# A change to a kernel

A Trainium2 kernel in raw Bass. Each change is traced through the code before it is run; then its result is given, and at the end why.

## The inputs

The reference program's inputs, by name, type and shape:

~~~text
x: float32 [1024, 128]
src: int32 [32768]
dst: int32 [32768]
edge_attr_64: float32 [32768, 64]
L0_gnn_mW1: float32 [320, 256]
L0_gnn_mb1: float32 [256]
L0_gnn_mW2: float32 [256, 256]
L0_gnn_mb2: float32 [256]
L0_gnn_mW3: float32 [256, 128]
L0_gnn_mb3: float32 [128]
L0_gnn_uW1: float32 [384, 256]
L0_gnn_ub1: float32 [256]
L0_gnn_uW2: float32 [256, 256]
L0_gnn_ub2: float32 [256]
L0_gnn_uW3: float32 [256, 128]
L0_gnn_ub3: float32 [128]
L1_gnn_W: float32 [128, 128]
L1_gnn_b: float32 [128]
~~~

## The kernel

This version passes the check below. Parts that the changes do not touch are left out, as marked.

~~~python
from contextlib import ExitStack
import concourse.bass as bass
from concourse import mybir
P = 128
ALU = mybir.AluOpType
ACT = mybir.ActivationFunctionType
F32 = mybir.dt.float32
F32R = mybir.dt.float32r
BF16 = mybir.dt.bfloat16
F16 = mybir.dt.float16
I32 = mybir.dt.int32
AX_X = mybir.AxisListType.X
LN_EPS = 1e-5
def gnn_preln_kernel(nc, x, src_cols, dst_cols, edge_attr_t, mW1, mb1, mW2, mb2_cols, mW3, mb3,
                     uW1, ub1_cols, uW2, ub2_cols, uW3, ub3, gcn_W, gcn_b, out):
    N, D = x.shape
    TILES = src_cols.shape[1]
    ED = edge_attr_t.shape[0]
    H = mW2.shape[0]
    NC = N // P
    KH = H // P
    GT = 4
    GE = GT * P
    GROUPS = TILES // GT
    HB = 512
    GB = 3
    NH = N // HB
    HC = NC // NH
    halves_by_m = [(n, m) for n in range(NH) for m in range(KH)]
    VT = 6
    NW = 64
    WD = N // NW
    WK = WD * NC
    PAIRS = NW // 2
    PD = 2 * WD
    PK = 2 * WK
    MORE = NW * TILES
    WARM = 12
    PAD = 2 * VT
    CAP = 4096
    PIECES = NC * NC
    HOT = 4
    PAIR_ATT = 32
    DR, DN, DP = 3, 342, 344
    IN_ROWS = (0, 2)
    DT = GT - 1
    assert D == P and 2 * ED == P and H == 2 * P and GROUPS % 2 == 0
    table_a = nc.dram_tensor("table_a", [N, H], F32).ap()
    table_b = nc.dram_tensor("table_b", [N, H], F32).ap()
    with ExitStack() as ctx:
        def sb(name, shape, dt=F32):
            return ctx.enter_context(nc.sbuf_tensor(name, shape, dt))
        def sem(name):
            return ctx.enter_context(nc.semaphore(name))
        bank = [ctx.enter_context(nc.psum_tensor(f"bank{i}", [P, HB], F32)) for i in range(8)]
# ... lines 56 to 65 left out
        x_sb = sb("x_sb", [P, NC, D])
# ... lines 67 to 79 left out
        ub3_all = sb("ub3_all", [P, D])
# ... lines 81 to 83 left out
        ident = sb("ident", [P, P])
# ... lines 85 to 91 left out
        root = sb("root", [P, 2, NC])
# ... lines 93 to 124 left out
        oh_low = sb("oh_low", [P, HOT, VT, P], BF16)
        oh_key = sb("oh_key", [P, HOT, VT, WK], BF16)
        ct_sb = sb("ct_sb", [P, NC, N])
        into_part = sb("into_part", [P, N])
        from_part = sb("from_part", [P, PAIRS, NC])
        deg_out = sb("deg_out", [P, NC])
        deg_in = sb("deg_in", [P, NC])
        cnt = sb("cnt", [P, NC])
        cb3 = sb("cb3", [P, NC, D])
        passes_f = sb("passes_f", [1, 2])
        passes_i = sb("passes_i", [1, 2], I32)
        zero_r = sb("zero_r", [1, P], F32R)
        mark = sb("mark", [1, 1])
# ... lines 138 to 152 left out
        ct_all = ct_sb[:, :, :].rearrange("p c n -> p (c n)")
# ... lines 154 to 156 left out
        xb_sb = x_sb
# ... lines 158 to 164 left out
        got = rows_sb[:, :].rearrange("p (b t s n) -> p b t s n", b=GB, t=GT, s=2)
# ... lines 166 to 175 left out
        ld_w = sem("ld_w")
        consts_pool = sem("consts_pool")
# ... lines 178 to 187 left out
        xb_ready = sem("xb_ready")
# ... lines 189 to 206 left out
        w_psum = sem("w_psum")
        w_out = sem("w_out")
# ... lines 209 to 212 left out
        ct_zero = sem("ct_zero")
        into_ready = sem("into_ready")
# ... lines 215 to 217 left out
        ga_done = [[sem(f"ga_done{b}_{j}") for j in range(GT)] for b in range(GB)]
        gb_done = [[sem(f"gb_done{b}_{j}") for j in range(GT)] for b in range(GB)]
        pair_added = sem("pair_added")
# ... lines 221 to 245 left out
        x1_ready = sem("x1_ready")
        var2_ready = sem("var2_ready")
        std2_ready = sem("std2_ready")
        h2n_ready = sem("h2n_ready")
        passes_ready = sem("passes_ready")
        zero_ready = sem("zero_ready")
        self_added = sem("self_added")
        ct_pass = sem("ct_pass")
        agg_pass = sem("agg_pass")
        h_part_hi = sem("h_part_hi")
        h_part_lo = sem("h_part_lo")
        agg_ready = sem("agg_ready")
        xw_psum = sem("xw_psum")
# ... lines 259 to 263 left out
        def exists(g):
            return not isinstance(g, int) or 0 <= g < GROUPS
        def wait(engine, semaphore, value):
            if not isinstance(value, int) or value > 0:
                engine.wait_ge(semaphore, value)
        FILL = 2
        def made_in(g):
            if g < FILL:
                return [2 * (g + 1), 2 * (g + 1) + 1]
            return [w for w in (g + 2 + FILL,) if w < NW]
        def counted_in(g):
            if 0 <= g <= FILL:
                return [2 * g, 2 * g + 1]
            return [w for w in (g + 1 + FILL,) if FILL < g and w < NW]
        def summed_in(g):
            pairs = [p for p in range(PAIRS) if 2 * p + 1 in counted_in(g - 1)]
            return pairs[0] if pairs else None
        LAST_SUM = NW - 1 - FILL
        FIRST = -2
        def is_first(g):
            return isinstance(g, int) and g == 0
        def run_groups(engine, group, start, after=None):
            for g in range(start, GROUPS + 1):
                group(g, g % 2, g // 2)
                if after and g in after:
                    after[g]()
        @block.sync
        def _(sp):
            for n in range(NH):
                sp.dma_start(x_sb[:, n * HC:(n + 1) * HC, :],
                             x[n * HB:(n + 1) * HB, :].rearrange("(c p) d -> p c d", p=P)).then_inc(ld_x[n], 16)
            sp.dma_start(w1_sb[:, :, :], mW1[0:2 * D, :].rearrange("(k p) n -> p k n", p=P)).then_inc(ld_w1, 16)
            sp.dma_start(u1_sb[:, :, :], uW1.rearrange("(k p) n -> p k n", p=P)).then_inc(ld_u, 16)
            sp.dma_start(w2_sb[:, :, :], mW2.rearrange("(k p) n -> p k n", p=P)).then_inc(ld_u, 16)
            sp.dma_start(dst_i, dst_cols).then_inc(ld_idx, 16)
            sp.dma_start(src_i, src_cols).then_inc(ld_idx, 16)
            sp.dma_start(b1_all[:, :], mb1.partition_broadcast(P)).then_inc(ld_b1, 16)
            loads = [
                (w1e_sb[0:ED, :], mW1[2 * D:2 * D + ED, :]),
                (w1e_sb[ED:P, :], mW1[2 * D:2 * D + ED, :]),
                (ub1_sb[:, :], ub1_cols),
                (b2_sb[:, :], mb2_cols),
                (w3_sb[:, :, :], mW3.rearrange("(k p) n -> p k n", p=P)),
                (b3_all[:, :], mb3.partition_broadcast(P)),
                (u2_sb[:, :, :], uW2.rearrange("(k p) n -> p k n", p=P)),
                (ub2_sb[:, :], ub2_cols),
                (u3_sb[:, :, :], uW3.rearrange("(k p) n -> p k n", p=P)),
                (ub3_all[:, :], ub3.partition_broadcast(P)),
                (gw_sb[:, :], gcn_W),
                (gb_all[:, :], gcn_b.partition_broadcast(P)),
            ]
            for to, frm in loads:
                sp.dma_start(to, frm).then_inc(ld_w, 16)
            def load_edges(g, b):
                cols = edge_attr_t[:, bass.ds(g * GE, GE)]
                sp.dma_start(e_raw[0:ED, b, :], cols).then_inc(e_loaded[b], 16)
                sp.dma_start(e_raw[ED:P, b, :], cols).then_inc(e_loaded[b], 16)
            load_edges(0, 0)
            load_edges(1, 1)
            for pair in range(NC // 2):
                sp.wait_ge(tab_a_ready, pair + 1)
                rows = slice(2 * pair * P, 2 * (pair + 1) * P)
                sp.dma_start(table_a[rows, :].rearrange("(c p) n -> p c n", p=P),
                             tab_sb[:, 2 * pair:2 * pair + 2, 0, :]).then_inc(tab_a_stored, 16)
            for pair in range(NC // 2):
                sp.wait_ge(tab_b_ready, pair + 1)
                rows = slice(2 * pair * P, 2 * (pair + 1) * P)
                sp.dma_start(table_b[rows, :].rearrange("(c p) n -> p c n", p=P),
                             tab_sb[:, 2 * pair:2 * pair + 2, 1, :]).then_inc(tab_b_stored, 16)
            for i in range(GROUPS // 2 - 1):
                for b in range(2):
                    sp.wait_ge(e_lo_ready, 2 * i + b + 1)
                    load_edges(2 * i + b + 2, b)
            for pair in range(NC // 2):
                sp.wait_ge(out_ready, pair + 1)
                rows = slice(2 * pair * P, 2 * (pair + 1) * P)
                sp.dma_start(out[rows, :].rearrange("(c p) d -> p c d", p=P),
                             o_sb[:, 2 * pair:2 * pair + 2, :]).then_inc(stored, 16)
            sp.wait_ge(stored, 16 * NC // 2)
        @block.gpsimd
        def _(pool):
            steps = [0]
            def step(ins):
                steps[0] += 1
                ins.then_inc(pool_step, 1)
                pool.wait_ge(pool_step, steps[0])
# ... lines 350 to 375 left out
            nc.gpsimd.tensor_tensor(w2_lo[:, :, :], w2_sb[:, :, :], w2_hi[:, :, :].bitcast(F32),
                                    ALU.subtract).then_inc(w_lo_ready, 1)
            pool.wait_ge(ld_idx, 32)
            pool.wait_ge(tab_a_stored, 16 * NC // 2)
            def gather_a(g, t):
                b, tile = g % GB, g * GT + t
                nc.gpsimd.indirect_dma_start(
                    got[:, b, t, 0, :], None, table_a,
                    bass.IndirectOffsetOnAxis(ap=ends_i[:, 0, tile:tile + 1], axis=0),
                ).then_inc(ga_done[b][t], 16)
            def gather_b(g, t):
                b, tile = g % GB, g * GT + t
                nc.gpsimd.indirect_dma_start(
                    got[:, b, t, 1, :], None, table_b,
                    bass.IndirectOffsetOnAxis(ap=ends_i[:, 1, tile:tile + 1], axis=0),
                ).then_inc(gb_done[b][t], 16)
            for t in range(GT):
                gather_a(0, t)
            pool.wait_ge(tab_b_stored, 16 * NC // 2)
            for t in range(GT):
                gather_b(0, t)
            for g in range(1, GROUPS):
                if g == 2:
                    pool.wait_ge(uh_psum, KH * NH)
                if g >= GB:
                    pool.wait_ge(z1t_psum, KH * (g - GB + 1))
                for t in range(GT):
                    gather_a(g, t)
                    gather_b(g, t)
            pool.wait_ge(ld_w, 16 * 12)
            nc.gpsimd.tensor_tensor(xb_sb[:, :, :], x_sb[:, :, :],
                                    ub3_all[:, :].unsqueeze(1).broadcast_to([P, NC, D]), ALU.add).then_inc(xb_ready, 1)
            pool.wait_ge(into_ready, 1)
            diagonal = ct_all[:, 0:(NC - 1) * (N + P)].rearrange("p (s n) -> p s n", n=N + P)[:, :, 0:P]
            nc.gpsimd.tensor_tensor(diagonal, diagonal, ident[:, :].unsqueeze(1).broadcast_to([P, NC - 1, P]), ALU.add)
            diagonal = ct_all[:, (NC - 1) * (N + P):NC * N]
            nc.gpsimd.tensor_tensor(diagonal, diagonal, ident[:, :], ALU.add).then_inc(self_added, 1)
        @block.tensor
        def _(pe):
            pe.wait_ge(consts_pool, 7)
            def turn_ends():
                pe.wait_ge(ends_ready, 1)
                for half in range(2):
                    mm = nc.tensor.transpose(bank[6][:, half * P:(half + 1) * P], dst_f[:, half * P:(half + 1) * P], ident[:, :])
                mm.then_inc(ends_turned, 1)
            def spread_ends():
                pe.wait_ge(end_mm_ready, 1)
                for which in range(2):
                    for half in range(2):
                        col = end_mm[:, half, which:which + 1].broadcast_to([P, NW])
                        mm = nc.tensor.matmul(bank[7][0:NW, (2 * which + half) * P:(2 * which + half + 1) * P], col,
                                              ident[:, :], start=(which == 0 and half == 0), stop=True,
                                              skip_group_check=True)
                mm.then_inc(end_mm_psum, 1)
            def turn_starts():
                pe.wait_ge(lo_ready, 1)
                nc.tensor.matmul(bank[6][0:1, 0:NW], lo_c[:, :], ident[0:NW, 0:NW], start=True, stop=True,
                                 skip_group_check=True)
                nc.tensor.matmul(bank[6][0:1, NW:2 * NW], more_c[:, :], upto[:, :], start=False, stop=True,
                                 skip_group_check=True).then_inc(lo_psum, 1)
            def keep_busy(times):
                for _ in range(times):
                    nc.tensor.matmul(bank[5][:, 0:P], ident[:, :], ident[:, :], start=True, stop=True)
# ... lines 439 to 489 left out
            def first_layer(g, b, n, k):
# ... lines 491 to 498 left out
                for t in range(GT):
                    if k == 0 and t % 2 == 0:
                        pe.wait_ge(pair_added, 2 * g + (t // 2 + 1))
                    mm = nc.tensor.matmul(z1t_bank[k][:, t * P:(t + 1) * P], got[:, g % GB, t, 0, part], ident[:, :],
                                          start=False, stop=True, is_transpose=True, skip_group_check=True)
                mm.then_inc(z1t_psum, 1)
            def second_layer(g, b, m):
                if m == 0:
                    pe.wait_ge(h1_lo_ready, 2 * g + 2)
                wait(pe, h2_ready, 2 * g + m - 1)
                parts = [(w, a, k) for w, a in ((w2_hi, h1_hi), (w2_lo, h1_hi), (w2_hi, h1_lo)) for k in range(KH)]
                for n, (w, a, k) in enumerate(parts):
                    mm = nc.tensor.matmul(z2_bank[m][:, :], w[:, k, m * P:(m + 1) * P], a[:, b, k, :],
                                          start=(n == 0), stop=(n == len(parts) - 1))
                mm.then_inc(z2_psum, 1)
            def messages(g):
                pe.wait_ge(h2_ready, 2 * g + 2)
                wait(pe, m_lo_ready, g)
                for t in range(GT):
                    for k in range(KH):
                        mm = nc.tensor.matmul(msg_bank[:, t * D:(t + 1) * D], h2_sb[:, k, t * P:(t + 1) * P],
                                              w3_sb[:, k, :], start=(t == 0 and k == 0), stop=(k == KH - 1),
                                              skip_group_check=True)
                mm.then_inc(m_psum, 1)
            def wait_incidence(g, t):
                if t < DT:
                    pe.wait_ge(inc_ready, DT * g + (t + 1))
                else:
                    pe.wait_ge(last_inc_ready, g + 1)
            def scatter(g, b, t):
                if t == 0:
                    pe.wait_ge(m_lo_ready, g + 1)
                wait_incidence(g, t)
                for part in (m_hi, m_lo):
                    for n in range(NH):
                        mm = nc.tensor.matmul(acc_bank[n][:, :], part[:, b, t, :], inc[:, t, n * HB:(n + 1) * HB],
                                              start=(is_first(g) and t == 0 and part is m_hi), stop=False,
                                              skip_group_check=True)
                mm.then_inc(scattered, 1)
            def count_window(w):
                pe.wait_ge(w_hot, w + 1)
                if w % 2 == 0:
                    wait(pe, w_out, w // 2 - 1)
                at = (w // 2) % 2 * PK + w % 2 * WK
                for j in range(VT):
                    mm = nc.tensor.matmul(bank[2][:, at:at + WK], oh_low[:, w % HOT, j, :], oh_key[:, w % HOT, j, :],
                                          start=(j == 0), stop=(j == VT - 1), skip_group_check=True)
                mm.then_inc(w_psum, 1)
            def more_windows():
                visits = pe.value_load(rows_i[0:1, 2 * NW - 1:2 * NW], min_val=1, max_val=MORE)
                with pe.Fori(0, visits) as v:
                    pe.wait_ge(more_hot, v + 1)
                    nc.tensor.matmul(bank[2][:, 0:WK], oh_low[:, 0, 0, :], oh_key[:, 0, 0, :],
                                     start=True, stop=True, skip_group_check=True).then_inc(more_psum, 1)
            def count_ends():
                pe.wait_ge(into_ready, 1)
                for c in range(NC):
                    mm = nc.tensor.matmul(bank[2][:, HB // 2 + HC * 4 + c:HB // 2 + HC * 4 + c + 1], into_part[:, c * P:(c + 1) * P], ones_col[:, :],
                                          start=(c == 0), stop=True, skip_group_check=True)
                mm.then_inc(into_psum, 1)
            def add_bias_of_sums():
                pe.wait_ge(cb3_ready, 1)
                for c in range(NC):
                    nc.tensor.matmul(acc_bank[c // 4][:, (c % 4) * P:(c % 4 + 1) * P], cb3[:, c, :], ident[:, :],
                                     start=False, stop=False, is_transpose=True, skip_group_check=True)
            def last_scatter(g, b):
                pe.wait_ge(m_lo_ready, g + 1)
                for n in range(NH):
                    for t in range(GT):
                        if n == 0:
                            wait_incidence(g, t)
                        for part in (m_hi, m_lo):
                            mm = nc.tensor.matmul(acc_bank[n][:, :], part[:, b, t, :], inc[:, t, n * HB:(n + 1) * HB],
                                                  start=False, stop=(t == GT - 1 and part is m_lo),
                                                  skip_group_check=True)
                    mm.then_inc(sums_ready, 1)
# ... lines 575 to 611 left out
            def update_second(n, m):
                if m == 0:
                    pe.wait_ge(u1_ready, KH * (n + 1))
                for kk in range(KH):
                    mm = nc.tensor.matmul(u2_bank[n][m][:, :], u2_sb[:, kk, m * P:(m + 1) * P],
                                          uh_sb[:, kk, n * HB:(n + 1) * HB], start=(kk == 0), stop=(kk == KH - 1))
                mm.then_inc(u2_psum, 1)
            def update_third(n):
                pe.wait_ge(u2_ready, KH * (n + 1))
                for c in range(n * HC, (n + 1) * HC):
                    for kk in range(KH):
                        mm = nc.tensor.matmul(u3_bank[n][:, (c % HC) * D:(c % HC + 1) * D],
                                              u_a[:, kk, c * P:(c + 1) * P], u3_sb[:, kk, :],
                                              start=(kk == 0 and c % HC == 0), stop=(kk == KH - 1), skip_group_check=True)
                mm.then_inc(u3_psum, 1)
# ... lines 627 to 632 left out
            def times_w(n):
                pe.wait_ge(agg_ready, n + 1)
                for c in range(n * HC, (n + 1) * HC):
                    mm = nc.tensor.matmul(xw_bank[c // 2][:, (c % 2) * D:(c % 2 + 1) * D], agg_sb[:, c * P:(c + 1) * P],
                                          gw_sb[:, :], start=(c % 2 == 0), stop=True, skip_group_check=True)
                    if c % 2:
                        mm.then_inc(xw_psum, 1)
# ... lines 640 to 661 left out
        def _(act):
# ... lines 663 to 670 left out
            nc.scalar.activation(u_node[:, 1, :], u1_sb[:, 2, :], ACT.Copy, scale=-1.0).then_inc(u_node_ready, 1)
            nc.scalar.copy(w2_hi[:, :, :], w2_sb[:, :, :]).then_inc(w_hi_ready, 1)
            for n in range(NH):
                act.wait_ge(ht_psum, n + 1)
                nc.scalar.activation(h_hi[:, n * HB:(n + 1) * HB], bank[n][:, :], ACT.Relu).then_inc(h_hi_ready, 1)
            for pair in range(NC // 2):
                act.wait_ge(tab_psum, pair + 1)
                nc.scalar.copy(tab_sb[:, 2 * pair:2 * pair + 2, 0, :],
                               tab_bank[pair][:, :].rearrange("p (c n) -> p c n", c=2)).then_inc(tab_a_ready, 1)
            def clear_counts(chunks):
                for c in chunks:
                    nc.scalar.activation(ct_sb[:, c, :], iota_h[:, 0:N], ACT.Copy, scale=0.0).then_inc(ct_zero, 1)
            act.wait_ge(dve_step, 2)
            clear_counts(range(0, NC - 2))
            def relu_first(g, b, k):
                act.wait_ge(z1t_psum, KH * g + k + 1)
                wait(act, z2_psum, 2 * g - 2)
                nc.scalar.activation(h1_hi[:, b, k, :], z1t_bank[k][:, :], ACT.Relu).then_inc(h1_hi_ready, 1)
            def relu_second(g, m):
                act.wait_ge(z2_psum, 2 * g + m + 1)
                wait(act, m_psum, g)
                nc.scalar.activation(h2_sb[:, m, :], z2_bank[m][:, :], ACT.Relu, bias=b2_sb[:, m:m + 1]).then_inc(h2_ready, 1)
            def distance(g, t):
                if t < DT:
                    wait(act, inc_ready, DT * (g - 1) + t + 1)
                else:
                    wait(act, last_inc_ready, g)
                to, of = dist[:, t, 0:N], iota_h[:, 0:N]
                if t in IN_ROWS:
                    to = dist[:, t, :].rearrange("p (r n) -> p r n", r=DR)[:, :, 0:DN]
                    of = iota_h[:, :].rearrange("p (r n) -> p r n", r=DR)
                nc.scalar.activation(to, of, ACT.Abs,
                                     bias=neg_mid[:, bass.ds(g * GT + t, 1)]).then_inc(dist_ready, 1)
            def last_gap(g):
                act.wait_ge(dist_ready, GT * g + GT)
                nc.scalar.activation(dist[:, DT, 0:N], dist[:, DT, 0:N], ACT.Abs,
                                     bias=neg_gap[:, bass.ds(g * GT + DT, 1)]).then_inc(gap_ready, 1)
            def last_incidence(g):
                act.wait_ge(gap_ready, g + 1)
                wait(act, scattered, GT * g)
                tile = bass.ds(g * GT + DT, 1)
                nc.scalar.activation(inc[:, DT, 0:N], dist[:, DT, 0:N], ACT.Relu, bias=times[:, tile],
                                     scale=neg_times[:, tile]).then_inc(last_inc_ready, 1)
            def high_messages(g, b):
                act.wait_ge(m_psum, g + 1)
                wait(act, scattered, GT * (g - 1))
                nc.scalar.copy(m_hi[:, b, :, :].rearrange("p t d -> p (t d)"), msg_bank[:, :]).then_inc(m_hi_ready, 1)
            def round_edges(g, b, n):
                act.wait_ge(e_loaded[b], 32 * (n + 1))
                wait(act, z1t_psum, KH * (g - 2) + 1)
                nc.scalar.copy(e_parts[:, b, :], e_raw[:, b, :]).then_inc(e_hi_ready, 1)
            def group(g, b, i):
                now, nxt, past = exists(g), exists(g + 1), exists(g - 1)
# ... lines 724 to 727 left out
                if now:
                    relu_second(g, 0)
                if past:
                    distance(g - 1, 3)
                if now:
                    relu_second(g, 1)
                if past:
                    last_gap(g - 1)
                if nxt:
                    relu_first(g + 1, 1 - b, 0)
                if past:
                    last_incidence(g - 1)
                if nxt:
                    relu_first(g + 1, 1 - b, 1)
                if now:
                    distance(g, 0)
                    high_messages(g, b)
                    distance(g, 1)
            act.wait_ge(ld_w, 16 * 12)
            for k in range(KH * NH):
                m, n = k // NH, k % NH
                act.wait_ge(uh_psum, k + 1)
                nc.scalar.activation(uh_sb[:, m, n * HB:(n + 1) * HB], bank[k % 2][:, :], ACT.Identity,
                                     bias=ub1_sb[:, m:m + 1]).then_inc(uh_ready, 1)
            clear_counts(range(NC - 2, NC))
            nc.scalar.copy(w1e_hi[:, :], w1e_sb[:, :]).then_inc(w1e_hi_ready, 1)
            round_edges(0, 0, 0)
            act.wait_ge(mids_ready, 1)
            run_groups(act, group, FIRST + 1)
            act.wait_ge(sums_ready, 1)
            nc.scalar.copy(sum_t[:, 0:HB], acc_bank[0][:, :]).then_inc(sum_ready[0], 1)
            for k, (n, m) in enumerate(halves_by_m):
                act.wait_ge(u1_added, k + 1)
# ... lines 761 to 766 left out
            for n in range(NH):
                half = slice(n * HC, (n + 1) * HC)
                act.wait_ge(var2_ready, n + 1)
                nc.scalar.activation(root[:, :, half], root[:, :, half], ACT.Sqrt).then_inc(std2_ready, 1)
                act.wait_ge(h2n_ready, n + 1)
                nc.scalar.activation(m_hi[:, n, :, :], h_sb[:, half, :], ACT.Relu).then_inc(h_part_hi, 1)
            nc.scalar.activation(gelu_1[:, :], ones_col[0:1, :], ACT.Gelu)
            act.wait_ge(passes_ready, 1)
            passes = act.value_load(passes_i[0:1, 0:1], min_val=1, max_val=2)
            act.wait_ge(agg_pass, passes + 1)
            for n in range(NH):
                nc.scalar.copy(agg_sb[:, n * HB:(n + 1) * HB], agg_bank[n][:, :]).then_inc(agg_ready, 1)
            for pair in range(NC // 2):
                part = slice(2 * pair, 2 * pair + 2)
# ... lines 781 to 783 left out
        def _(dve):
            steps = [0]
            def step(ins):
                steps[0] += 1
                ins.then_inc(dve_step, 1)
            def settle():
                dve.wait_ge(dve_step, steps[0])
            def row_stats(rows, chunks, ready):
                for c in chunks:
                    step(nc.vector.bn_stats(stats[:, c, :], rows[:, c, :]))
                settle()
                for c in chunks:
                    step(nc.vector.bn_aggr(mv[:, c, :], stats[:, c, :]))
                settle()
                part = slice(chunks[0], chunks[-1] + 1)
                nc.vector.tensor_scalar(root[:, 0, part], mv[:, part, 1], LN_EPS, None, ALU.add).then_inc(ready, 1)
            def normalise(rows, chunks, final):
                part = slice(chunks[0], chunks[-1] + 1)
                step(nc.vector.reciprocal(inv_root[:, 0, part], root[:, 0, part]))
                settle()
                for c in chunks:
                    hh = nc.vector.tensor_scalar(h_sb[:, c, :], rows[:, c, :], mv[:, c, 0:1], rstd[:, c:c + 1],
                                                 ALU.subtract, ALU.mult)
                hh.then_inc(final, 1)
# ... lines 808 to 842 left out
            for pair in range(NC // 2):
                dve.wait_ge(tab_psum, NC // 2 + pair + 1)
                nc.vector.tensor_tensor(tab_sb[:, 2 * pair:2 * pair + 2, 1, :],
                                        tab_bank[pair][:, :].rearrange("p (c n) -> p c n", c=2),
                                        b1_all[:, :].unsqueeze(1).broadcast_to([P, 2, H]), ALU.add).then_inc(tab_b_ready, 1)
            def low_edges(g, b):
                dve.wait_ge(e_hi_ready, g + 1)
                nc.vector.tensor_tensor(e_parts[ED:P, b, :], e_raw[ED:P, b, :], e_parts[ED:P, b, :].bitcast(F32),
                                        ALU.subtract).then_inc(e_lo_ready, 1)
            def low_first(g, b, k):
                dve.wait_ge(h1_hi_ready, KH * g + k + 1)
                nc.vector.scalar_tensor_tensor(h1_lo[:, b, k, :], z1t_bank[k][:, :], 0.0,
                                               h1_hi[:, b, k, :].bitcast(F32), ALU.max,
                                               ALU.subtract).then_inc(h1_lo_ready, 1)
            def low_messages(g, b):
                dve.wait_ge(m_hi_ready, g + 1)
                nc.vector.tensor_tensor(m_lo[:, b, :, :].rearrange("p t d -> p (t d)"), msg_bank[:, :],
                                        m_hi[:, b, :, :].rearrange("p t d -> p (t d)").bitcast(F32),
                                        ALU.subtract).then_inc(m_lo_ready, 1)
            def incidence(g, t):
                dve.wait_ge(dist_ready, GT * g + (t + 1))
                wait(dve, scattered, GT * g + (t - 3))
                tile = bass.ds(g * GT + t, 1)
                to, of = inc[:, t, 0:N], dist[:, t, 0:N]
                if t in IN_ROWS:
                    to = inc[:, t, :].rearrange("p (r n) -> p r n", r=DR)
                    of = dist[:, t, :].rearrange("p (r n) -> p r n", r=DR)[:, :, 0:DN]
                nc.vector.tensor_scalar(to, of, half_gap[:, tile], times[:, tile],
                                        ALU.is_equal, ALU.mult).then_inc(inc_ready, 1)
            def group(g, b, i):
                now, nxt, past = exists(g), exists(g + 1), exists(g - 1)
                makes = made_in(g)
                steady = makes and g >= FILL
                if steady:
                    w = makes[0]
                    tile0 = window_tile(w)
                    one_hots(w, tile0, (0, 1))
                if past:
                    incidence(g - 1, 1)
                if nxt:
                    add_pairs(g + 1)
                if steady:
                    one_hots(w, tile0, (2,))
                if past:
                    incidence(g - 1, 2)
                if exists(g + 2):
                    low_edges(g + 2, b)
                if nxt:
                    low_first(g + 1, 1 - b, 0)
                if steady:
                    one_hots(w, tile0, (3,))
                if nxt:
                    low_first(g + 1, 1 - b, 1)
                if steady:
                    one_hots(w, tile0, (4, 5))
                if now:
                    incidence(g, 0)
                    low_messages(g, b)
                if not steady:
                    for w in makes:
                        one_hots(w, window_tile(w), range(VT))
                pair = summed_in(g)
                if pair is not None:
                    pair_out(pair)
            def add_pairs(g):
                b, n = g % GB, g // GB
                for half in range(2):
                    tiles = slice(2 * half, 2 * half + 2)
                    for t in (2 * half, 2 * half + 1):
                        dve.wait_ge(ga_done[b][t], 16 * (n + 1))
                        dve.wait_ge(gb_done[b][t], 16 * (n + 1))
                    nc.vector.tensor_tensor(got[:, b, tiles, 0, :], got[:, b, tiles, 0, :], got[:, b, tiles, 1, :],
                                            ALU.add).then_inc(pair_added, 1)
            def window_tile(w):
                return dve.value_load(rows_i[0:1, bass.ds(w, 1)], min_val=0, max_val=TILES - 1)
            def one_hot(slot, j, tile, base):
                nc.vector.tensor_scalar(oh_low[:, slot, j, :], iota_h[:, 0:P], low_f[:, bass.ds(tile, 1)], None, ALU.is_equal)
                return nc.vector.tensor_scalar(oh_key[:, slot, j, :], iota_h[:, 0:WK], key_f[:, bass.ds(tile, 1)], base,
                                               ALU.subtract, ALU.is_equal)
            def one_hots(w, tile0, tiles):
                if tiles[0] == 0:
                    wait(dve, w_psum, w - HOT + 1)
                base = minus_base[:, bass.ds(w, 1)]
                for j in tiles:
                    hot = one_hot(w % HOT, j, tile0 + j, base)
                    if j == VT - 1:
                        hot.then_inc(w_hot, 1)
            def pair_out(p):
                dve.wait_ge(w_psum, 2 * p + 2)
                counts = ct_sb[:, :, bass.ds(p * PD, PD)]
                found = bank[2][:, p % 2 * PK:(p % 2 + 1) * PK].rearrange("p (d a) -> p a d", a=NC)
                nc.vector.tensor_tensor(counts, counts, found, ALU.add).then_inc(w_out, 1)
                dve.wait_ge(w_out, p + 1)
                nc.vector.tensor_reduce(into_part[:, bass.ds(p * PD, PD)], counts.rearrange("p a d -> p d a"),
                                        AX_X, ALU.add)
                nc.vector.tensor_reduce(from_part[:, bass.ds(p, 1), :].rearrange("p w a -> p (w a)"), counts,
                                        AX_X, ALU.add).then_inc(w_sums, 1)
            def more_windows():
                dve.wait_ge(ct_zero, NC)
                lo_row, until_row = rows_f[:, 0, :], rows_f[:, 1, :]
                which, began, first, number = [pick_f[:, k:k + 1] for k in range(4)]
                done = [0]
                def then(ins):
                    done[0] += 1
                    ins.then_inc(more_step, 1)
                STEPS = 11
                counts = bank[2][:, 0:WK]
                visits = dve.value_load(rows_i[0:1, 2 * NW - 1:2 * NW], min_val=1, max_val=MORE)
                with dve.Fori(0, visits) as v:
                    then(nc.vector.tensor_scalar(over_f[:, 0, :], until_row, visit_f[:, :], None, ALU.is_le))
                    dve.wait_ge(more_step, v * STEPS + done[0])
                    then(nc.vector.tensor_reduce(which, over_f[:, 0, :], AX_X, ALU.add))
                    then(nc.vector.tensor_tensor(over_f[:, 1, :], over_f[:, 0, :], until_row, ALU.mult))
                    dve.wait_ge(more_step, v * STEPS + done[0])
                    then(nc.vector.tensor_reduce(began, over_f[:, 1, :], AX_X, ALU.max))
                    then(nc.vector.scalar_tensor_tensor(over_f[:, 0, :], w_row[:, :], which, lo_row, ALU.is_equal, ALU.mult))
                    dve.wait_ge(more_step, v * STEPS + done[0])
                    then(nc.vector.tensor_reduce(first, over_f[:, 0, :], AX_X, ALU.add))
                    then(nc.vector.tensor_scalar(number, visit_f[:, :], began, float(VT), ALU.subtract, ALU.add))
                    dve.wait_ge(more_step, v * STEPS + done[0])
                    then(nc.vector.tensor_copy(more_i[:, 0:1], which))
                    then(nc.vector.tensor_tensor(more_i[:, 1:2], first, number, ALU.add))
                    dve.wait_ge(more_step, v * STEPS + done[0])
                    then(nc.vector.tensor_scalar(visit_f[:, :], visit_f[:, :], 1.0, None, ALU.add))
                    w = dve.value_load(more_i[0:1, 0:1], min_val=0, max_val=NW - 1)
                    tile = dve.value_load(more_i[0:1, 1:2], min_val=0, max_val=TILES + VT)
                    one_hot(0, 0, tile, minus_base[:, bass.ds(w, 1)]).then_inc(more_hot, 1)
                    dve.wait_ge(more_psum, v + 1)
                    to = ct_sb[:, :, bass.ds(w * WD, WD)]
                    then(nc.vector.tensor_tensor(to, to, counts.rearrange("p (d a) -> p a d", a=NC), ALU.add))
                    dve.wait_ge(more_step, v * STEPS + done[0])
                assert done[0] == STEPS
            def sum_counts():
                dve.wait_ge(w_sums, PAIRS)
                nc.vector.tensor_reduce(deg_out[:, :], from_part[:, :, :].rearrange("p w a -> p a w"),
                                        AX_X, ALU.add).then_inc(into_ready, 1)
            def count_passes():
                step(nc.vector.tensor_scalar(passes_f[:, 0:1], rows_i[:, 2 * NW - 1:2 * NW], float(P),
                                             float(VT * P + CAP), ALU.mult, ALU.add))
                settle()
                step(nc.vector.tensor_scalar(passes_f[:, 0:1], passes_f[:, 0:1], float(2 * CAP) - 0.5, None, ALU.is_gt))
                settle()
                step(nc.vector.tensor_scalar(passes_i[:, 0:1], passes_f[:, 0:1], 1.0, None, ALU.add))
                nc.vector.tensor_scalar(passes_i[:, 1:2], passes_f[:, 0:1], float(PIECES - 1), 1.0, ALU.mult,
                                        ALU.add).then_inc(passes_ready, 1)
            def degrees():
                dve.wait_ge(into_psum, 1)
                step(nc.vector.tensor_copy(deg_in[:, :], bank[2][:, HB // 2 + HC * 4:HB // 2 + HC * 4 + NC]))
                settle()
                step(nc.vector.tensor_scalar(root[:, 1, :], deg_in[:, :], 1.0, None, ALU.add))
                dve.wait_ge(into_ready, 1)
                step(nc.vector.tensor_tensor(cnt[:, :], deg_in[:, :], deg_out[:, :], ALU.add))
                settle()
                nc.vector.tensor_tensor(cb3[:, :, :], b3_all[:, :].unsqueeze(1).broadcast_to([P, NC, D]),
                                        cnt[:, :].unsqueeze(2).broadcast_to([P, NC, D]), ALU.mult).then_inc(cb3_ready, 1)
            dve.wait_ge(end_mm_psum, 1)
            first, last = bank[7][0:NW, 0:TILES], bank[7][0:NW, TILES:2 * TILES]
            step(nc.vector.tensor_scalar(in_w[:, 0, :], first, node_0[:, :], float(WD - 1), ALU.subtract, ALU.is_le))
# ... lines 1001 to 1020 left out
            settle()
            nc.vector.tensor_tensor(more_c[:, :], more_c[:, :], ident[0:NW, NW - 1:NW], ALU.add).then_inc(lo_ready, 1)
            def middles():
                step(nc.vector.tensor_tensor(neg_mid[:, :], src_f[:, 0:TILES], dst_f[:, 0:TILES], ALU.add))
# ... lines 1025 to 1050 left out
            def round_counts(chunks):
                for c in chunks:
                    rounded = nc.vector.tensor_copy(ct_r[:, c * N:(c + 1) * N], ct_sb[:, c, :])
                return rounded
            def rest_of_counts():
                dve.wait_ge(agg_pass, 2)
                pieces = dve.value_load(passes_i[0:1, 1:2], min_val=1, max_val=PIECES)
                with dve.Fori(0, pieces) as u:
                    part = bass.ds(u * P, P)
                    nc.vector.tensor_tensor(ct_r[:, part], ct_all[:, part], ct_r[:, part].bitcast(F32), ALU.subtract)
                nc.vector.memset(mark[:, :], 0.0).then_inc(ct_pass, 1)
            dve.wait_ge(self_added, 1)
            dve.wait_ge(z2_psum, KH * GROUPS)
            round_counts(range(HC, NC))
            nc.vector.tensor_scalar(zero_r[:, :], iota_h[0:1, 0:P], 0.0, None, ALU.mult).then_inc(zero_ready, 1)
            dve.wait_ge(sums_ready, 2)
            nc.vector.tensor_copy(sum_t[:, HB:N], acc_bank[1][:, :]).then_inc(sum_ready[1], 1)
            for k, (n, m) in enumerate(halves_by_m):
                dve.wait_ge(u1_psum, k + 1)
                nc.vector.tensor_tensor(uh_sb[:, m, n * HB:(n + 1) * HB], u1_bank[n][m][:, :],
                                        uh_sb[:, m, n * HB:(n + 1) * HB], ALU.add).then_inc(u1_added, 1)
            round_counts(range(HC)).then_inc(ct_pass, 1)
            chunks_of = [range(n * HC, (n + 1) * HC) for n in range(NH)]
            def residual(n):
                half = slice(n * HC, (n + 1) * HC)
                dve.wait_ge(u3_psum, n + 1)
                step(nc.vector.tensor_tensor(x1_sb[:, half, :].rearrange("p c d -> p (c d)"), u3_bank[n][:, :],
                                             xb_sb[:, half, :].rearrange("p c d -> p (c d)"), ALU.add))
            dve.wait_ge(xb_ready, 1)
            def low_part(n):
                half = slice(n * HC, (n + 1) * HC)
                dve.wait_ge(h_part_hi, n + 1)
                nc.vector.scalar_tensor_tensor(m_lo[:, n, :, :], h_sb[:, half, :], 0.0, m_hi[:, n, :, :].bitcast(F32),
                                               ALU.max, ALU.subtract).then_inc(h_part_lo, 1)
# ... lines 1085 to 1102 left out
            def before_gelu(pair):
                dve.wait_ge(xw_psum, pair + 1)
                for c in (2 * pair, 2 * pair + 1):
                    pre = nc.vector.scalar_tensor_tensor(o_sb[:, c, :], xw_bank[pair][:, (c % 2) * D:(c % 2 + 1) * D],
                                                         dinv[:, c:c + 1], gb_all[:, :], ALU.mult, ALU.add)
                pre.then_inc(pre_ready, 1)
            def after_gelu(pair):
                part = slice(2 * pair, 2 * pair + 2)
                dve.wait_ge(gelu_ready, pair + 1)
                nc.vector.tensor_tensor(o_sb[:, part, :], o_sb[:, part, :], x1_sb[:, part, :],
                                        ALU.add).then_inc(out_ready, 1)
# ... lines 1114 to 1118 left out
def kernel(**inputs):
# ... lines 1120 to 1123 left out
    tiles = a["src"].shape[0] // P
    def columns(v, n):
        return np.ascontiguousarray(v.reshape(-1, n).T)
    def row(v):
        return np.ascontiguousarray(v.reshape(1, -1))
    L = "L0_gnn_"
# ... lines 1130 to 1144 left out
    args = [nc.dram_tensor(k, list(v.shape), mybir.dt.from_np(v.dtype), kind="ExternalInput").ap()
            for k, v in arrays.items()]
    out = nc.dram_tensor("out", list(a["x"].shape), F32, kind="ExternalOutput").ap()
# ... lines 1148 to 1151 left out
~~~

## The check

Each version is built for the chip and then run in the instruction-level simulator with its race detector on. The run must end, and the outputs must be finite and agree with the reference within bounds. A version can fail by a data race, a semaphore race, a deadlock, NaN or inf, wrong values, a read of memory that it has not written, or a refusal by the build. The simulator fills memory that was never written with NaN and refuses most reads of bytes that still belong to an earlier tile.

## Change 1, to the kernel above

~~~diff
--- before.py
+++ after.py
@@ -42,7 +42,7 @@
     HOT = 4
     PAIR_ATT = 32
     DR, DN, DP = 3, 342, 344
-    IN_ROWS = (0, 2)
+    IN_ROWS = (0, 1, 2)
     DT = GT - 1
     assert D == P and 2 * ED == P and H == 2 * P and GROUPS % 2 == 0
     table_a = nc.dram_tensor("table_a", [N, H], F32).ap()
@@ -128,7 +128,6 @@
         into_part = sb("into_part", [P, N])
         from_part = sb("from_part", [P, PAIRS, NC])
         deg_out = sb("deg_out", [P, NC])
-        deg_in = sb("deg_in", [P, NC])
         cnt = sb("cnt", [P, NC])
         cb3 = sb("cb3", [P, NC, D])
         passes_f = sb("passes_f", [1, 2])
@@ -249,7 +248,6 @@
         h2n_ready = sem("h2n_ready")
         passes_ready = sem("passes_ready")
         zero_ready = sem("zero_ready")
-        self_added = sem("self_added")
         ct_pass = sem("ct_pass")
         agg_pass = sem("agg_pass")
         h_part_hi = sem("h_part_hi")
@@ -402,14 +400,6 @@
                 for t in range(GT):
                     gather_a(g, t)
                     gather_b(g, t)
-            pool.wait_ge(ld_w, 16 * 12)
-            nc.gpsimd.tensor_tensor(xb_sb[:, :, :], x_sb[:, :, :],
-                                    ub3_all[:, :].unsqueeze(1).broadcast_to([P, NC, D]), ALU.add).then_inc(xb_ready, 1)
-            pool.wait_ge(into_ready, 1)
-            diagonal = ct_all[:, 0:(NC - 1) * (N + P)].rearrange("p (s n) -> p s n", n=N + P)[:, :, 0:P]
-            nc.gpsimd.tensor_tensor(diagonal, diagonal, ident[:, :].unsqueeze(1).broadcast_to([P, NC - 1, P]), ALU.add)
-            diagonal = ct_all[:, (NC - 1) * (N + P):NC * N]
-            nc.gpsimd.tensor_tensor(diagonal, diagonal, ident[:, :], ALU.add).then_inc(self_added, 1)
         @block.tensor
         def _(pe):
             pe.wait_ge(consts_pool, 7)
@@ -521,7 +511,7 @@
                                               skip_group_check=True)
                 mm.then_inc(m_psum, 1)
             def wait_incidence(g, t):
-                if t < DT:
+                if t < DT or g == GROUPS - 1:
                     pe.wait_ge(inc_ready, DT * g + (t + 1))
                 else:
                     pe.wait_ge(last_inc_ready, g + 1)
@@ -538,7 +528,7 @@
             def count_window(w):
                 pe.wait_ge(w_hot, w + 1)
                 if w % 2 == 0:
-                    wait(pe, w_out, w // 2 - 1)
+                    wait(pe, w_out, w // 2)
                 at = (w // 2) % 2 * PK + w % 2 * WK
                 for j in range(VT):
                     mm = nc.tensor.matmul(bank[2][:, at:at + WK], oh_low[:, w % HOT, j, :], oh_key[:, w % HOT, j, :],
@@ -696,7 +686,7 @@
                 else:
                     wait(act, last_inc_ready, g)
                 to, of = dist[:, t, 0:N], iota_h[:, 0:N]
-                if t in IN_ROWS:
+                if t in IN_ROWS and g < GROUPS - 1:
                     to = dist[:, t, :].rearrange("p (r n) -> p r n", r=DR)[:, :, 0:DN]
                     of = iota_h[:, :].rearrange("p (r n) -> p r n", r=DR)
                 nc.scalar.activation(to, of, ACT.Abs,
@@ -731,11 +721,11 @@
                     distance(g - 1, 3)
                 if now:
                     relu_second(g, 1)
-                if past:
+                if past and now:
                     last_gap(g - 1)
                 if nxt:
                     relu_first(g + 1, 1 - b, 0)
-                if past:
+                if past and now:
                     last_incidence(g - 1)
                 if nxt:
                     relu_first(g + 1, 1 - b, 1)
@@ -750,6 +740,11 @@
                 nc.scalar.activation(uh_sb[:, m, n * HB:(n + 1) * HB], bank[k % 2][:, :], ACT.Identity,
                                      bias=ub1_sb[:, m:m + 1]).then_inc(uh_ready, 1)
             clear_counts(range(NC - 2, NC))
+            act.wait_ge(ct_zero, NC)
+            act.wait_ge(consts_pool, 7)
+            diagonal = ct_all[:, 0:(NC - 1) * (N + P)].rearrange("p (s n) -> p s n", n=N + P)[:, :, 0:P]
+            nc.scalar.copy(diagonal, ident[:, :].unsqueeze(1).broadcast_to([P, NC - 1, P])).then_inc(ct_zero, 1)
+            nc.scalar.copy(ct_all[:, (NC - 1) * (N + P):NC * N], ident[:, :]).then_inc(ct_zero, 1)
             nc.scalar.copy(w1e_hi[:, :], w1e_sb[:, :]).then_inc(w1e_hi_ready, 1)
             round_edges(0, 0, 0)
             act.wait_ge(mids_ready, 1)
@@ -864,7 +859,7 @@
                 wait(dve, scattered, GT * g + (t - 3))
                 tile = bass.ds(g * GT + t, 1)
                 to, of = inc[:, t, 0:N], dist[:, t, 0:N]
-                if t in IN_ROWS:
+                if t in IN_ROWS and g < GROUPS - 1:
                     to = inc[:, t, :].rearrange("p (r n) -> p r n", r=DR)
                     of = dist[:, t, :].rearrange("p (r n) -> p r n", r=DR)[:, :, 0:DN]
                 nc.vector.tensor_scalar(to, of, half_gap[:, tile], times[:, tile],
@@ -873,46 +868,60 @@
                 now, nxt, past = exists(g), exists(g + 1), exists(g - 1)
                 makes = made_in(g)
                 steady = makes and g >= FILL
+                pair = summed_in(g)
                 if steady:
                     w = makes[0]
                     tile0 = window_tile(w)
-                    one_hots(w, tile0, (0, 1))
+                    one_hots(w, tile0, (0,))
+                if nxt:
+                    add_pair(g + 1, 0)
                 if past:
                     incidence(g - 1, 1)
                 if nxt:
-                    add_pairs(g + 1)
-                if steady:
-                    one_hots(w, tile0, (2,))
+                    add_pair(g + 1, 1)
+                if pair is not None:
+                    pair_out(pair)
                 if past:
                     incidence(g - 1, 2)
+                if steady:
+                    one_hots(w, tile0, (1,))
+                if nxt:
+                    low_first(g + 1, 1 - b, 0)
                 if exists(g + 2):
                     low_edges(g + 2, b)
                 if nxt:
-                    low_first(g + 1, 1 - b, 0)
+                    low_first(g + 1, 1 - b, 1)
+                if steady:
+                    one_hots(w, tile0, (2,))
+                if pair is not None:
+                    pair_sums(pair)
                 if steady:
                     one_hots(w, tile0, (3,))
-                if nxt:
-                    low_first(g + 1, 1 - b, 1)
+                if now:
+                    incidence(g, 0)
                 if steady:
                     one_hots(w, tile0, (4, 5))
                 if now:
-                    incidence(g, 0)
                     low_messages(g, b)
                 if not steady:
                     for w in makes:
                         one_hots(w, window_tile(w), range(VT))
-                pair = summed_in(g)
-                if pair is not None:
-                    pair_out(pair)
-            def add_pairs(g):
+                if g == 0:
+                    biased_rows()
+                if g == GROUPS:
+                    incidence(g - 1, 3)
+            def biased_rows():
+                dve.wait_ge(ld_w, 16 * 12)
+                nc.vector.tensor_tensor(xb_sb[:, :, :], x_sb[:, :, :],
+                                        ub3_all[:, :].unsqueeze(1).broadcast_to([P, NC, D]), ALU.add).then_inc(xb_ready, 1)
+            def add_pair(g, half):
                 b, n = g % GB, g // GB
-                for half in range(2):
-                    tiles = slice(2 * half, 2 * half + 2)
-                    for t in (2 * half, 2 * half + 1):
-                        dve.wait_ge(ga_done[b][t], 16 * (n + 1))
-                        dve.wait_ge(gb_done[b][t], 16 * (n + 1))
-                    nc.vector.tensor_tensor(got[:, b, tiles, 0, :], got[:, b, tiles, 0, :], got[:, b, tiles, 1, :],
-                                            ALU.add).then_inc(pair_added, 1)
+                tiles = slice(2 * half, 2 * half + 2)
+                for t in (2 * half, 2 * half + 1):
+                    dve.wait_ge(ga_done[b][t], 16 * (n + 1))
+                    dve.wait_ge(gb_done[b][t], 16 * (n + 1))
+                nc.vector.tensor_tensor(got[:, b, tiles, 0, :], got[:, b, tiles, 0, :], got[:, b, tiles, 1, :],
+                                        ALU.add).then_inc(pair_added, 1)
             def window_tile(w):
                 return dve.value_load(rows_i[0:1, bass.ds(w, 1)], min_val=0, max_val=TILES - 1)
             def one_hot(slot, j, tile, base):
@@ -932,13 +941,15 @@
                 counts = ct_sb[:, :, bass.ds(p * PD, PD)]
                 found = bank[2][:, p % 2 * PK:(p % 2 + 1) * PK].rearrange("p (d a) -> p a d", a=NC)
                 nc.vector.tensor_tensor(counts, counts, found, ALU.add).then_inc(w_out, 1)
+            def pair_sums(p):
                 dve.wait_ge(w_out, p + 1)
+                counts = ct_sb[:, :, bass.ds(p * PD, PD)]
                 nc.vector.tensor_reduce(into_part[:, bass.ds(p * PD, PD)], counts.rearrange("p a d -> p d a"),
                                         AX_X, ALU.add)
                 nc.vector.tensor_reduce(from_part[:, bass.ds(p, 1), :].rearrange("p w a -> p (w a)"), counts,
                                         AX_X, ALU.add).then_inc(w_sums, 1)
             def more_windows():
-                dve.wait_ge(ct_zero, NC)
+                dve.wait_ge(ct_zero, NC + 2)
                 lo_row, until_row = rows_f[:, 0, :], rows_f[:, 1, :]
                 which, began, first, number = [pick_f[:, k:k + 1] for k in range(4)]
                 done = [0]
@@ -987,11 +998,10 @@
                                         ALU.add).then_inc(passes_ready, 1)
             def degrees():
                 dve.wait_ge(into_psum, 1)
-                step(nc.vector.tensor_copy(deg_in[:, :], bank[2][:, HB // 2 + HC * 4:HB // 2 + HC * 4 + NC]))
-                settle()
-                step(nc.vector.tensor_scalar(root[:, 1, :], deg_in[:, :], 1.0, None, ALU.add))
+                step(nc.vector.tensor_copy(root[:, 1, :], bank[2][:, HB // 2 + HC * 4:HB // 2 + HC * 4 + NC]))
                 dve.wait_ge(into_ready, 1)
-                step(nc.vector.tensor_tensor(cnt[:, :], deg_in[:, :], deg_out[:, :], ALU.add))
+                settle()
+                step(nc.vector.scalar_tensor_tensor(cnt[:, :], root[:, 1, :], -2.0, deg_out[:, :], ALU.add, ALU.add))
                 settle()
                 nc.vector.tensor_tensor(cb3[:, :, :], b3_all[:, :].unsqueeze(1).broadcast_to([P, NC, D]),
                                         cnt[:, :].unsqueeze(2).broadcast_to([P, NC, D]), ALU.mult).then_inc(cb3_ready, 1)
@@ -1059,7 +1069,7 @@
                     part = bass.ds(u * P, P)
                     nc.vector.tensor_tensor(ct_r[:, part], ct_all[:, part], ct_r[:, part].bitcast(F32), ALU.subtract)
                 nc.vector.memset(mark[:, :], 0.0).then_inc(ct_pass, 1)
-            dve.wait_ge(self_added, 1)
+            dve.wait_ge(w_out, PAIRS)
             dve.wait_ge(z2_psum, KH * GROUPS)
             round_counts(range(HC, NC))
             nc.vector.tensor_scalar(zero_r[:, :], iota_h[0:1, 0:P], 0.0, None, ALU.mult).then_inc(zero_ready, 1)
~~~

### Trace

1. The hunks in order.
 - `IN_ROWS` gains tile 1: layout of `dist` and `inc` row 1.
 - `deg_in` buffer and `self_added` semaphore removed.
 - Pool loses the `xb_sb` add and the diagonal adds, with the waits `ld_w` 192 and `into_ready` 1.
 - `wait_incidence`: tile 3 of the last group now waits on `inc_ready`.
 - `count_window`: `w_out` wait rises from `w // 2 - 1` to `w // 2` (bank 2).
 - `distance` and `incidence`: row layout only for `g < GROUPS - 1`.
 - ACT `last_gap` and `last_incidence` skipped at g = GROUPS.
 - ACT copies `ident` onto the diagonal of `ct_all`; `ct_zero` reaches NC+2.
 - DVE `group` reordered; `pair_out` moved earlier and split from `pair_sums`; `biased_rows` at g = 0; `incidence(g-1, 3)` at g = GROUPS.
 - `more_windows` waits `ct_zero` NC+2.
 - `degrees` uses `root[:, 1, :]` and -2.0.
 - `round_counts` waits `w_out` PAIRS instead of `self_added`.

2. Sizes. `dst_f` is transposed in two halves of 128 and `spread_ends` puts TILES columns per end, so TILES = 256 and GROUPS = 64. The diagonal `s*(N+P)` fits N = 1024, NC = 8: 7·1152 = 8064, and 8064 to 8192 is the last 128 columns. NW = 64, PAIRS = 32, WD = 16, WK = 128, PK = 256.

3. Row layout for tile 1. `dist[:, t, :]` splits into 3 rows of 344 (342 used) and `inc[:, t, :]` into 3 of 342. Those are uniform along t, and tile 2 already takes this form. Writer and reader carry the same condition `t in IN_ROWS and g < GROUPS - 1`, so at g = 63 both use the plain `0:N`. Could the layout change between g = 62 and g = 63 leave an unordered overlap? `distance(63, 1)` waits `inc_ready` 3·62+2 = 188, which is `incidence(62, 1)`, the last reader. Closed.

4. The last group's tile 3. DVE calls give `inc_ready` in order: (g,0), (g,1), (g,2), so after (63,2) it is 192. The new `incidence(63, 3)` makes 193, and PE waits `DT * g + (t + 1)` = 189+4 = 193. It waits `dist_ready` 4·63+4 = 256, which is ACT's `distance(63, 3)` in ACT group 64, still under `if past`. It waits `scattered` 4·63 = 252, all scatters through group 62; `last_scatter` adds none. That also orders DVE's write of `inc[:, 3]` after ACT's `last_incidence(62)`, through `last_inc_ready` and the PE scatter. The highest printed `last_inc_ready` target is now 63, and ACT makes 63. `dist` holds |iota + neg_mid| because `last_gap` is skipped, which is the form `is_equal` with `half_gap` needs. `half_gap` is filled in `middles`, partly left out; whether every fourth column is written cannot be read, although `neg_mid` is formed over all `0:TILES`.

5. `xb_sb` in place on DVE at g = 0. It aliases `x_sb`. Could another engine still read x? The readers shown are `row_stats` and `normalise` on DVE, producing h, from which the tables come. Before `biased_rows`, DVE has run `add_pair(1, ...)` and waited on `ga_done` and `gb_done`, whose gathers follow `tab_a_stored` and `tab_b_stored`. Everything feeding the tables is therefore complete. `ub3_all` is covered by `dve.wait_ge(ld_w, 16 * 12)`, the total of all twelve loads, none of which depends on DVE. `xb_ready` is incremented before DVE waits for it.

6. The diagonal on ACT. `clear_counts(range(0, NC - 2))` gives 6 and the second call 2, so `ct_zero` 8 is reached by earlier ACT work and `act.wait_ge(ct_zero, NC)` can pass. `consts_pool` 7 covers `ident`. The two copies cover disjoint bytes. ACT may read a broadcast SBUF operand; the copy is 3-D. Is DVE's first add to `ct_sb` after the copies? `more_windows` waits NC+2. Its call is left out, but its additions must precede `pair_sums`, since no later line sums `ct_sb` again; it therefore stands before `pair_out(0)`.

7. Arithmetic with the diagonal inside the counts. `into_part` sums over chunks a and `count_ends` over partitions, so each column gains exactly 1: bank 2 holds deg_in+1, which is what `root[:, 1, :]` needs. `from_part` summed over pairs gains 1 per (p, a), because column c·128+p lies in one pair. `cnt` = (in+1) - 2 + (out+1) = in + out. The `settle()` before `scalar_tensor_tensor` covers the `root` copy and `into_ready` covers `deg_out`. Its two tensor inputs are both in SBUF from partition 0. `ct_sb` ends with counts plus identity as before.

8. Pair order. `made_in`: g=-1 gives 0,1; g=0 gives 2,3; g=1 gives 4,5; g=2 gives 6. `counted_in`: 0 gives 0,1; 1 gives 2,3; 2 gives 4,5; 3 gives 6. `summed_in`: g=1 pair 0, g=2 pair 1, g=3 pair 2, g=5 pair 3, and g=61 pair 31. `w_out` reaches 32, meeting `dve.wait_ge(w_out, PAIRS)`.

9. Does the stronger `w_out` wait close a cycle? Window 2 (PE group 1) waits `w_out` 1, made in DVE group 1. Window 8 (PE group 5) waits 4, made by `pair_out(3)` in DVE group 5. Window 62 (PE group 59) waits 31, from `pair_out(30)` in DVE group 59. So PE group g waits on DVE group g, and DVE must reach `pair_out` without PE group g. Before it at g = 5:
 - `one_hots(9)` waits `w_psum` 6 (window 5, PE group 2).
 - `add_pair(6, ...)` waits gathers, which need `z1t_psum` 2·4 = 8, layer-one groups 0 to 3.
 - `incidence(4, 1)` waits `scattered` 14 (group 3, tile 1) and `dist_ready` 18, at the end of ACT group 4, after `high_messages(4)`.
 - `pair_out(3)` waits `w_psum` 8 (window 7, PE group 4).
 
 The PE `group` body is left out, but `low_messages(g)` ends DVE group g and needs `messages(g)` there, which places `messages(4)` in PE group 4; `incidence(g-1, ...)` in DVE group g pairs with `scatter(g-1)` in PE group g, which places `scatter(3)` in PE group 4. No printed dependency reaches PE group 5.

10. Bank 2. Windows 2p+2 and later are written only after `pair_out(p)` has completed, and `pair_out(p)` waits both of its windows. TensorE writes and VectorE reads of that bank do not overlap at all, which the Trainium skill's PSUM page requires for one bank and quadrant.

11. Remaining reorderings. `pair_sums` waits `w_out` p+1 before reading, and comes before `sum_counts` waits `w_sums` 32. `low_edges(g+2)` now follows `low_first(g+1, 0)`; the latter needs `z1t` of g+1, whose edges came from `low_edges(g+1)` one group earlier. `incidence(g, 0)` now precedes one-hots 4 and 5 of window g+4; it needs `scattered` 4g-3 and ACT's `distance(g, 0)`, while that window is counted only in PE group g+1. The split one-hots still cover 0 to 5, and the slot wait sits on 0.

12. Pool's removed waits ordered only the work that moved: `ld_w` is repeated on DVE and `into_ready` is no longer needed, since nothing changes `ct_all` after the sums. Removed names have no remaining use in the printed lines.

13. Weighing. No fault is found. The riskiest access is the identity copy into `ct_all` beside DVE's counts, closed by `dve.wait_ge(ct_zero, NC + 2)`; next is the `w_out` wait against the unseen PE order. The forecast is a pass, with a hang the most likely alternative.

Verdict before the run: it passes the check (chance of passing: 82 in 100).

### Result

The version passed the check. It also gave the right result on a Trainium2 chip.

## Why change 1 passed

A near version failed with a data race:

~~~text
PsumBankConflict: PSUM bank conflict (core 0): DVE READ(bank2) and the earlier PE WRITE(bank2) both use PSUM bank 2, partitions 0-31, and nothing orders them: the earlier instruction is PE instruction #212 and engine DVE is only synchronized with PE instructions through #200.
Prior Instruction I-2189 :  PE Matmult out=[dt.float32@bank2_set+384:[[512, 128], [1, 128]]] in=[dt.bfloat16@oh_key_set+2944:[[3072, 128], [1, 128]], dt.bfloat16@oh_low_set+2944:[[3072, 128], [1, 128]]] start_tensor_calc=False stop_tensor_calc=True tile_size=(128, 128) tile_position=(0, 0)  update:S[w_psum]++1
[cut]
~~~

From that version to this one:

~~~diff
--- before.py
+++ after.py
@@ -529,5 +529,5 @@
                 pe.wait_ge(w_hot, w + 1)
                 if w % 2 == 0:
-                    wait(pe, w_out, w // 2 - 1)
+                    wait(pe, w_out, w // 2)
                 at = (w // 2) % 2 * PK + w % 2 * WK
                 for j in range(VT):
@@ -880,4 +880,6 @@
                 if nxt:
                     add_pair(g + 1, 1)
+                if pair is not None:
+                    pair_out(pair)
                 if past:
                     incidence(g - 1, 2)
@@ -893,5 +895,5 @@
                     one_hots(w, tile0, (2,))
                 if pair is not None:
-                    pair_out(pair)
+                    pair_sums(pair)
                 if steady:
                     one_hots(w, tile0, (3,))
@@ -940,5 +942,7 @@
                 found = bank[2][:, p % 2 * PK:(p % 2 + 1) * PK].rearrange("p (d a) -> p a d", a=NC)
                 nc.vector.tensor_tensor(counts, counts, found, ALU.add).then_inc(w_out, 1)
+            def pair_sums(p):
                 dve.wait_ge(w_out, p + 1)
+                counts = ct_sb[:, :, bass.ds(p * PD, PD)]
                 nc.vector.tensor_reduce(into_part[:, bass.ds(p * PD, PD)], counts.rearrange("p a d -> p d a"),
                                         AX_X, ALU.add)
~~~

The weak place is PSUM bank 2, where PE writes windows while DVE's `pair_out` reads. `pair_out(p)` waits `w_psum` 2p+2, which covers its own pair only. `wait(pe, w_out, w // 2)` closes the other side: window 2p+2 waits for `w_out` p+1, given when `pair_out(p)` has finished. Window 2p+3 follows it on PE.

The near version kept `w // 2 - 1`, so PE could write the next pair's columns of the same bank. Its message shows `bank2_set+384` = 256 + 128: the odd window of an odd pair. `oh_key_set+2944` = 3·768 + 5·128 is slot 3, j = 5. Likely this is window 3 against `pair_out(0)`: both fall in group 1, and #212 − #200 = 12 is two windows of `VT` matmuls. The message does not name the pair.

The starting kernel also had `w // 2 - 1`. There `pair_out` stood after `low_messages`, whose wait chain reaches PE's `messages(g)`; that likely covered the writes, but PE's group order is left out.

The deciding rule is in the message (bank 2, partitions 0-31, nothing orders them) and in the Trainium skill's PSUM page: guard by bank and quadrant, not address. The earlier `pair_out` gives `w_out` sooner; `pair_sums` still waits `w_out` p+1.

The trace in hindsight. The forecast was right. Step 10 decided it: windows 2p+2 and later wait for `pair_out(p)`, so bank 2 is never read and written at once during the counting. Step 9 recounts correctly: window 8 waits `w_out` 4, `pair_out(3)` is in DVE group 5, and nothing printed before it needs PE group 5. Step 9's placing of `messages(4)` and `scatter(3)`, step 6's place for the `more_windows` call and step 4's `half_gap` columns rested on left-out lines. The pass settles, for the run tested, the possible hang and the `half_gap` doubt. The chip's right result is separate evidence.

To carry over. When a PSUM read is moved earlier on VectorE while TensorE keeps writing other columns of that bank, check that a wait orders the whole bank and quadrant, then check that the stronger wait closes no cycle.
